# Re-timing of the mid-kernel schedule that streams later activation groups and FFN weight pieces into SBUF

A Trainium2 kernel in raw Bass for eight cores, reviewed for correctness before it was run.

## The reference

~~~python
import numpy as np
import jax
import jax.numpy as jnp
def _softmax(x, axis=-1):
    return jax.nn.softmax(x, axis=axis)
def _gelu(x):
    return jax.nn.gelu(x, approximate=True)
def _silu(x):
    return jax.nn.silu(x)
def _sigmoid(x):
    return jax.nn.sigmoid(x)
def _layernorm(x, axis=-1, eps=1e-5):
    m = jnp.mean(x, axis=axis, keepdims=True)
    v = jnp.var(x, axis=axis, keepdims=True)
    return (x - m) / jnp.sqrt(v + eps)
def _scatter_add(tgt, idx, src, axis=0):
    return tgt.at[idx].add(src)
def _segment_sum(src, seg, n):
    return jax.ops.segment_sum(src, seg, n)
kernel_name = 'mk_seq_postln_d1_jaxref_1024_683f3a'
def setup_inputs(seed: int = 0):
    np.random.seed(seed)
    _w = jnp.asarray
    def _L0_attn_setup():
        import jax, jax.numpy as jnp
        import numpy as np
        DIM = 1024
        NUM_HEADS = 16
        NUM_KV_HEADS = 2
        HEAD_DIM = DIM // NUM_HEADS
        REPEATS = NUM_HEADS // NUM_KV_HEADS
        WINDOW = 256
        HALF = WINDOW // 2
        BATCH, SEQ = (2, 2048)
        key = jax.random.key(seed)
        ks = jax.random.split(key, 9)
        sc = 1.0 / np.sqrt(DIM)
        return {'x': jax.random.normal(ks[0], (BATCH, SEQ, DIM), jnp.float32), 'Wq': jax.random.normal(ks[1], (DIM, NUM_HEADS * HEAD_DIM), jnp.float32) * sc, 'bq': jax.random.normal(ks[2], (NUM_HEADS * HEAD_DIM,), jnp.float32) * 0.01, 'Wk': jax.random.normal(ks[3], (DIM, NUM_KV_HEADS * HEAD_DIM), jnp.float32) * sc, 'bk': jax.random.normal(ks[4], (NUM_KV_HEADS * HEAD_DIM,), jnp.float32) * 0.01, 'Wv': jax.random.normal(ks[5], (DIM, NUM_KV_HEADS * HEAD_DIM), jnp.float32) * sc, 'bv': jax.random.normal(ks[6], (NUM_KV_HEADS * HEAD_DIM,), jnp.float32) * 0.01, 'Wo': jax.random.normal(ks[7], (DIM, DIM), jnp.float32) * sc, 'bo': jax.random.normal(ks[8], (DIM,), jnp.float32) * 0.01}
    _L0_attn_in = _L0_attn_setup()
    def _L0_ffn_setup():
        import jax, jax.numpy as jnp
        import numpy as np
        DIM = 1024
        def _reference_tuple_inner(x, W_r, W_k, W_v, mu_r, mu_k):
            B, T, C = x.shape
            x_prev = jnp.concatenate([jnp.zeros((B, 1, C), x.dtype), x[:, :-1, :]], axis=1)
            xr = mu_r * x + (1.0 - mu_r) * x_prev
            xk = mu_k * x + (1.0 - mu_k) * x_prev
            r = jax.nn.sigmoid(jnp.einsum('btc,dc->btd', xr, W_r))
            k = jnp.einsum('btc,dc->btd', xk, W_k)
            k_act = jnp.square(jax.nn.relu(k))
            out = r * jnp.einsum('btc,dc->btd', k_act, W_v)
            new_state = x[:, -1, :]
            return (out, new_state)
        key = jax.random.key(seed)
        ks = jax.random.split(key, 6)
        B, T, C = (8, 2048, DIM)
        x = jax.random.normal(ks[0], (B, T, C), dtype=jnp.float32)
        s = 1.0 / np.sqrt(C)
        W_r = jax.random.uniform(ks[1], (C, C), jnp.float32, -s, s)
        W_k = jax.random.uniform(ks[2], (C, C), jnp.float32, -s, s)
        W_v = jax.random.uniform(ks[3], (C, C), jnp.float32, -s, s)
        mu_r = jax.random.uniform(ks[4], (C,), jnp.float32)
        mu_k = jax.random.uniform(ks[5], (C,), jnp.float32)
        return {'x': x, 'W_r': W_r, 'W_k': W_k, 'W_v': W_v, 'mu_r': mu_r, 'mu_k': mu_k}
    _L0_ffn_in = _L0_ffn_setup()
    _d = {
        "L0_attn_x": _L0_attn_in["x"],
        "L0_attn_Wq": _L0_attn_in["Wq"],
        "L0_attn_bq": _L0_attn_in["bq"],
        "L0_attn_Wk": _L0_attn_in["Wk"],
        "L0_attn_bk": _L0_attn_in["bk"],
        "L0_attn_Wv": _L0_attn_in["Wv"],
        "L0_attn_bv": _L0_attn_in["bv"],
        "L0_attn_Wo": _L0_attn_in["Wo"],
        "L0_attn_bo": _L0_attn_in["bo"],
        "L0_ffn_W_r": _L0_ffn_in["W_r"],
        "L0_ffn_W_k": _L0_ffn_in["W_k"],
        "L0_ffn_W_v": _L0_ffn_in["W_v"],
        "L0_ffn_mu_r": _L0_ffn_in["mu_r"],
        "L0_ffn_mu_k": _L0_ffn_in["mu_k"],
    }
    _x0 = _d["L0_attn_x"]
    _d["L0_attn_x"] = jax.random.normal(jax.random.fold_in(jax.random.key(seed), 1), (4, 4096, 1024), dtype=_x0.dtype)
    del _x0
    return _d
def reference(L0_attn_x, L0_attn_Wq, L0_attn_bq, L0_attn_Wk, L0_attn_bk, L0_attn_Wv, L0_attn_bv, L0_attn_Wo, L0_attn_bo, L0_ffn_W_r, L0_ffn_W_k, L0_ffn_W_v, L0_ffn_mu_r, L0_ffn_mu_k):
    def _L0_attn_ref(x, Wq, bq, Wk, bk, Wv, bv, Wo, bo):
        import jax, jax.numpy as jnp
        import numpy as np
        DIM = 1024
        NUM_HEADS = 16
        NUM_KV_HEADS = 2
        HEAD_DIM = DIM // NUM_HEADS
        REPEATS = NUM_HEADS // NUM_KV_HEADS
        WINDOW = 256
        HALF = WINDOW // 2
        BATCH, SEQ = (2, 2048)
        b, s, _ = x.shape
        q = (x @ Wq + bq).reshape(b, s, NUM_HEADS, HEAD_DIM).transpose(0, 2, 1, 3)
        k = (x @ Wk + bk).reshape(b, s, NUM_KV_HEADS, HEAD_DIM).transpose(0, 2, 1, 3)
        v = (x @ Wv + bv).reshape(b, s, NUM_KV_HEADS, HEAD_DIM).transpose(0, 2, 1, 3)
        kp = jnp.pad(k, ((0, 0), (0, 0), (HALF, HALF), (0, 0)))
        vp = jnp.pad(v, ((0, 0), (0, 0), (HALF, HALF), (0, 0)))
        idx = jnp.arange(s)[:, None] + jnp.arange(WINDOW)[None, :]
        k_win = kp[:, :, idx]
        v_win = vp[:, :, idx]
        qg = q.reshape(b, NUM_KV_HEADS, REPEATS, s, HEAD_DIM)
        scores = jnp.einsum('bgrsd,bgswd->bgrsw', qg, k_win)
        probs = jax.nn.softmax(scores, axis=-1)
        out = jnp.einsum('bgrsw,bgswd->bgrsd', probs, v_win)
        out = out.reshape(b, NUM_HEADS, s, HEAD_DIM).transpose(0, 2, 1, 3).reshape(b, s, DIM)
        return out @ Wo + bo
    def _L0_ffn_ref(x, W_r, W_k, W_v, mu_r, mu_k):
        import jax, jax.numpy as jnp
        import numpy as np
        DIM = 1024
        def _reference_tuple_inner(x, W_r, W_k, W_v, mu_r, mu_k):
            B, T, C = x.shape
            x_prev = jnp.concatenate([jnp.zeros((B, 1, C), x.dtype), x[:, :-1, :]], axis=1)
            xr = mu_r * x + (1.0 - mu_r) * x_prev
            xk = mu_k * x + (1.0 - mu_k) * x_prev
            r = jax.nn.sigmoid(jnp.einsum('btc,dc->btd', xr, W_r))
            k = jnp.einsum('btc,dc->btd', xk, W_k)
            k_act = jnp.square(jax.nn.relu(k))
            out = r * jnp.einsum('btc,dc->btd', k_act, W_v)
            new_state = x[:, -1, :]
            return (out, new_state)
        return _reference_tuple_inner(x, W_r, W_k, W_v, mu_r, mu_k)[0]
    x = L0_attn_x
    x = _layernorm(x + _L0_attn_ref(x, L0_attn_Wq, L0_attn_bq, L0_attn_Wk, L0_attn_bk, L0_attn_Wv, L0_attn_bv, L0_attn_Wo, L0_attn_bo), axis=-1)
    x = _layernorm(x + _L0_ffn_ref(x, L0_ffn_W_r, L0_ffn_W_k, L0_ffn_W_v, L0_ffn_mu_r, L0_ffn_mu_k), axis=-1)
    return x
~~~

## The kernel before

This version passed the check below.

~~~python
import numpy as np
import concourse.bass as bass
import concourse.mybir as mybir
from concourse.bass_utils import run_bass_kernel_spmd
from contextlib import ExitStack
F32 = mybir.dt.float32
BF16 = mybir.dt.bfloat16
AF = mybir.ActivationFunctionType
ALU = mybir.AluOpType
D = 1024
KC = 8
B_ = 4
S = 4096
T = 2048
NT = 17
NB = 33
NKEY = 19
XC = 192 + T + 128
NP = 4 * NB
NH = 8
F0 = 60
FP = 13
NSLOT = F0 + FP * NH + 6
BIG = 1.0e30
XW = (384, 512, 512, 512, 448)
XO = (0, 384, 896, 1408, 1920)
QLO = (128, 0, 0, 0, 0)
QHI = (384, 512, 512, 512, 320)
GSLOT = (None, 4, 22, 36, 48)
BT = 11
def plan_units():
    units, slot_units = [], {n: [] for n in range(-1, NSLOT)}
    def put(n, u):
        slot_units[n].append(len(units))
        units.append(u)
    put(-1, ("K", 0, 0))
    for dc in range(3):
        put(-1, ("q", 0, dc))
    todo = {0: [("q", 0, 3), ("q", 0, 4)], 1: [("q", 0, 5), ("q", 0, 6)], 2: [("q", 0, 7), ("V", 0, 0)]}
    todo.update({3: [("W", 0, 0)], 4: [("W", 0, 1)]})
    for g in range(1, 5):
        free = [n for n in range(GSLOT[g], NSLOT) if n not in (15, 16, 18, 19)]
        us = [("K", g, 0), ("V", g, 0), ("W", g, 0), ("W", g, 1)] + [("q", g, dc) for dc in range(8)]
        for n, u in zip(free, us):
            todo.setdefault(n, []).append(u)
    ffn = [("k", j) for j in range(4)] + [(a, t, nh) for a in "rv" for t in range(2) for nh in range(2)]
    for n in range(NSLOT):
        for u in todo.get(n, ()):
            put(n, u)
        tau, i = divmod(n - 10, 8)
        if 1 <= tau < NT and i in (0, 1):
            put(n, ("o", tau, i))
        if n in (15, 16):
            put(n, ("o", 0, n - 15))
        b, i = divmod(n - 2, 4)
        if 0 <= b < BT and n > 2:
            if n == 3:
                put(n, ("T", 0, 0))
            put(n, ("Tt"[i % 2], b, i // 2))
        h, f = divmod(n - F0, FP)
        if 0 <= h < NH and f < 12:
            u = ffn[f]
            put(n, ("k", h, u[1]) if u[0] == "k" else (u[0], 2 * h + u[1], u[2]))
    return units, slot_units
UNITS, SLOT = plan_units()
INDEX = {u: k for k, u in enumerate(UNITS)}
def plan_rows():
    load = [1.0 * (n + 1 < NP) for n in range(NSLOT + 8)]
    for n in range(NSLOT):
        for u in SLOT[n]:
            load[n] += 0.5 * (UNITS[u][0] in BY_ACT)
            load[n + 1] += 0.5 * (UNITS[u][0] == "k")
    for b in range(NB):
        load[4 * b + 8] += 0.5
    def place(first, reach):
        n = min(range(first, first + reach), key=lambda m: load[m])
        load[n] += 1.1
        return n
    sq1, y, sq2, fin = [], [], [], []
    tau = r = 0
    while tau < NT or r < 2 * NH:
        first = 17 if tau == 0 else 8 * tau + 12
        second = F0 + FP * (r // 2) + 13 + r % 2
        if r == 2 * NH or (tau < NT and first <= second):
            tail = tau in (0, NT - 1)
            sq1.append(place(first, 1 if tail else 2))
            y.append(place(sq1[-1] + 2, 1 if tail else 2))
            tau += 1
        else:
            tail = r >= 2 * NH - 2
            sq2.append(place(max([second] + [m + 1 for m in sq2[-1:]]), 1 if tail else 3))
            fin.append(place(max([sq2[-1] + 2] + [m + 1 for m in fin[-1:]]), 1 if tail else 3))
            r += 1
    return sq1, y, sq2, fin
def plan_loads():
    order = [("x", 2, j) for j in range(2)] + [("kf", 0, j) for j in range(4)] + [("r", 0, 0)]
    order += [("x", 3, j) for j in range(2)] + [("r", 0, j) for j in range(1, 4)] + [("vf", 0, j) for j in range(4)]
    slots = {9 + 3 * i // 2: u for i, u in enumerate(order)}
    slots.update({36: ("x", 4, 0), 37: ("x", 4, 1)})
    return slots
LOADS = plan_loads()
BY_ACT = "KVqkrT"
SQ1, YOUT, SQ2, FIN = plan_rows()
def plan_mix():
    slots = {}
    for h in range(NH):
        n = max(F0 + FP * h - 12, YOUT[2 * h + 2] + 3)
        slots.setdefault(n, []).append(("d", h, 0))
        for c in range(8):
            slots.setdefault(n + 1 + c // 2, []).append(("k", h, c))
            slots.setdefault(n + (5 + c // 2 if c < 4 else 3 + c), []).append(("r", h, c))
    return slots
MIX = plan_mix()
def plan_y():
    slots = {}
    for tau in range(NT):
        h = max(tau - 1, 0) // 2
        free = max(F0 + FP * (h - 1) - 12, YOUT[2 * h] + 3) + 1 if h >= 1 else 0
        slots.setdefault(max(YOUT[tau] + 1, free), []).append(tau)
    return slots
YT = plan_y()
ACT_COUNT, DVE_COUNT = [], []
for _u in UNITS:
    ACT_COUNT.append((ACT_COUNT[-1] if ACT_COUNT else 0) + (_u[0] in BY_ACT))
    DVE_COUNT.append((DVE_COUNT[-1] if DVE_COUNT else 0) + (_u[0] not in BY_ACT))
def build_nc():
    nc = bass.Bass("TRN2", target_bir_lowering=False)
    st = ExitStack()
    def dram(name, shape, kind="ExternalInput"):
        return nc.dram_tensor(name, shape, F32, kind=kind)
    def sb(name, shape, dt=BF16):
        return st.enter_context(nc.sbuf_tensor(name, shape, dt))
    def sem(name):
        return st.enter_context(nc.semaphore(name))
    xt_in = [dram("xt%d" % g, [2, 128, 4, XW[g]]) for g in range(5)]
    xres = dram("xres", [NT * 128, D])
    wq_in = dram("wq", [4, 128, KC, 256])
    wk_in = dram("wk", [128, KC, 128])
    wv_in = dram("wv", [128, KC, 128])
    wo_in = dram("wo", [4, 128, 2, D])
    wr_in = dram("wr", [4, 128, 2, D])
    wkf_in = dram("wkf", [4, 128, 2, D])
    wvf_in = dram("wvf", [4, 128, 2, D])
    cols_in = dram("cols", [128, 32])
    bo_in = dram("bo", [128, D])
    mask_in = dram("mask", [128, 2, 64])
    ident_in = dram("ident", [128, 256])
    out = dram("out", [T, D], "ExternalOutput")
    bufx = sb("bufx", [128, 2, KC, 512])
    bufq = sb("bufq", [128, KC, D])
    w16k = sb("w16k", [128, KC, 128])
    w16v = sb("w16v", [128, KC, 128])
    w16o = sb("w16o", [128, KC, D])
    w16r = sb("w16r", [128, KC, D])
    w16kf = sb("w16kf", [128, KC, D])
    w16vf = sb("w16vf", [128, KC, D])
    qy = sb("qy", [128, NT, 8, 128])
    k16 = sb("k16", [128, XC])
    vt = sb("vt", [128, 64 + XC + 64])
    v16 = sb("v16", [128, 2, NKEY, 128])
    p16 = sb("p16", [128, 2, 2, 2, 2, 320])
    pt = sb("pt", [128, 2, 2, 2, 5, 128])
    ao = sb("ao", [128, 2, 8, 128])
    zx = sb("zx", [128, 2, D], F32)
    yT = sb("yT", [128, 2, KC, 272])
    zb = sb("zb", [128, 2, D], F32)
    junk = sb("junk", [128, D])
    mask = sb("mask_s", [128, 2, 64])
    ident = sb("ident_s", [128, 256])
    cols = sb("cols_s", [128, 32], F32)
    bkm = sb("bkm", [128, 4], F32)
    nmax = sb("nmax", [128, 4, 2], F32)
    sall = sb("sall", [128, 2, 8], F32)
    rall = sb("rall", [128, 2, 8], F32)
    st1 = sb("st1", [128, 2, 12], F32)
    st2 = sb("st2", [128, 2, 12], F32)
    mhalf = sb("mhalf", [128, 1], F32)
    psc = st.enter_context(nc.psum_tensor("psc", [128, 4, 512], F32))
    po = st.enter_context(nc.psum_tensor("po", [128, 512], F32))
    pm = st.enter_context(nc.psum_tensor("pm", [128, 3, 512], F32))
    pm16 = pm[:, :, :].bitcast(BF16)
    xt = [bufx[:, g % 2, :, :].rearrange("p a b -> p (a b)")[:, 0:KC * XW[g]].rearrange("p (a b) -> p a b", b=XW[g])
          for g in range(5)]
    krelu = vt[:, 0:1024].rearrange("p (a b) -> p a b", b=512)
    wq = [bufq[:, 2 * j:2 * j + 2, :].rearrange("p a (b c) -> p (a b) c", c=256) for j in range(4)]
    rows64, eye = ident[:, 0:128], ident[:, 128:256]
    qb = qy[:, :, :, :].rearrange("p t a b -> p (t a b)").rearrange("p (s a b) -> p s a b", a=8, b=64)
    xr = [bufx[:, 1 - h, 0:4, :].rearrange("p a (b c) -> p (a b) c", c=256) for h in range(2)]
    xk = [bufx[:, 1 - h, 4:8, :].rearrange("p a (b c) -> p (a b) c", c=256) for h in range(2)]
    kact = [bufq[:, 2 * h:2 * h + 2, :].rearrange("p a (b c) -> p (a b) c", c=256) for h in range(2)]
    th = [bufq[:, 4 + 2 * h:6 + 2 * h, :].bitcast(F32).rearrange("p a b -> p (a b)") for h in range(2)]
    bq_s, bk_s, bv_s = cols[:, 0:8], cols[:, 8:9], cols[:, 9:10]
    m_lo, m_hi = cols[:, 10:11], cols[:, 11:12]
    mur_s, muk_s = cols[:, 12:20], cols[:, 20:28]
    d_cols, d_mask, d_ident = sem("d_cols"), sem("d_mask"), sem("d_ident")
    d_bo = [sem("d_bo%d" % j) for j in range(2)]
    d_wk, d_wv, d_wo = sem("d_wk"), sem("d_wv"), sem("d_wo")
    d_wr, d_wkf, d_wvf = sem("d_wr"), sem("d_wkf"), sem("d_wvf")
    d_wq = [sem("d_wq%d" % j) for j in range(4)]
    d_xt = [sem("d_xt%d" % g) for g in range(5)]
    d_xres = [sem("d_xres%d" % j) for j in range(2)]
    d_out = [sem("d_out%d" % j) for j in range(2)]
    d_pt = [[sem("d_pt%d%d" % (r, j)) for j in range(2)] for r in range(2)]
    d_yT = [sem("d_yT%d" % j) for j in range(2)]
    s_qk, s_mm, s_av, s_lo = sem("s_qk"), sem("s_mm"), sem("s_av"), sem("s_lo")
    s_cst, s_mx, s_rc, s_nm = sem("s_cst"), sem("s_mx"), sem("s_rc"), sem("s_nm")
    s_ed, s_z2, s_pc, s_d, s_xk = sem("s_ed"), sem("s_z2"), sem("s_pc"), sem("s_d"), sem("s_xk")
    s_ka, s_oh, s_xr = sem("s_ka"), sem("s_oh"), sem("s_xr")
    s_ex, s_ea, s_ao, s_sq1 = sem("s_ex"), sem("s_ea"), sem("s_ao"), sem("s_sq1")
    s_y, s_sq2, s_o = sem("s_y"), sem("s_sq2"), sem("s_o")
    s_p, s_ln1, s_ln2 = sem("s_p"), sem("s_ln1"), sem("s_ln2")
    def group(column):
        return max(g for g in range(5) if XO[g] <= column)
    def key_group(b):
        return group(64 * b + 319)
    def value_group(b):
        return group(min(128 * (b // 2 + 2 + b % 2), XC - 1))
    def tensor(e):
        def qk(n):
            b, j = divmod(n, 4)
            if j == 0:
                e.wait_ge(s_ea, ACT_COUNT[INDEX[("K", key_group(b), 0)]])
            if b == 0 or 64 * b + 128 in XO:
                e.wait_ge(s_ea, ACT_COUNT[INDEX[("q", group(64 * b + 128), 2 * j + 1)]])
            if n >= 2:
                e.wait_ge(s_ex, n - 1)
            for g in range(2):
                e.matmul(psc[:, 2 * (n % 2) + g, 0:320],
                         qb[64 * g:64 * g + 64, b + 1, 2 * j:2 * j + 2, :],
                         k16[64 * g:64 * g + 64, 64 * b:64 * b + 320],
                         start=True, stop=False)
            for g in range(2):
                edges = psc[:, 2 * (n % 2) + g, 0:320].rearrange("p (c w) -> p c w", w=64)[:, 0:5:4, :]
                mm = e.matmul(edges, rows64[64 * g:64 * g + 64, :], mask[64 * g:64 * g + 64, :, :],
                              start=False, stop=True)
            mm.then_inc(s_qk, 1)
        def unit(u):
            kind, a, b = UNITS[u]
            bank = u % 3
            if u >= 3:
                if UNITS[u - 3][0] in BY_ACT:
                    e.wait_ge(s_ea, ACT_COUNT[u - 3])
                else:
                    e.wait_ge(s_ed, DVE_COUNT[u - 3])
            if kind in "Tt":
                g = "Tt".index(kind)
                if kind == "T":
                    e.wait_ge(s_nm, 2 * a + b + 1)
                src = p16[:, a % 2, b, g, :, :].rearrange("p s w -> p (s w)")
                for c in range(5):
                    mm = e.transpose(pm16[:, bank, 128 * c:128 * c + 128], src[:, 128 * c:128 * c + 128], eye)
            elif kind == "W":
                e.wait_ge(s_ea, ACT_COUNT[INDEX[("V", a, 0)]])
                if a == 0:
                    e.wait_ge(s_cst, 1)
                for c in range(-(-XW[a] // 128)):
                    lo = XO[a] + 64 - 64 * b + 128 * c
                    mm = e.transpose(pm16[:, bank, 128 * c:128 * c + 128], vt[:, lo:lo + 128], eye)
            elif kind in "KV":
                w, w_sem = (w16k, d_wk) if kind == "K" else (w16v, d_wv)
                if kind == "K":
                    e.wait_ge(d_xt[a], 32)
                if a == 0:
                    e.wait_ge(w_sem, 16)
                for kc in range(KC):
                    mm = e.matmul(pm[:, bank, 0:XW[a]], w[:, kc, :], xt[a][:, kc, :],
                                  start=(kc == 0), stop=(kc == KC - 1))
            elif kind == "q":
                if a == 0 and b % 2 == 0:
                    e.wait_ge(d_wq[b // 2], 16)
                for kc in range(KC):
                    mm = e.matmul(pm[:, bank, 0:QHI[a] - QLO[a]],
                                  wq[b // 2][:, kc, 128 * (b % 2):128 * (b % 2) + 128],
                                  xt[a][:, kc, QLO[a]:QHI[a]],
                                  start=(kc == 0), stop=(kc == KC - 1))
            elif kind == "o":
                if b == 0:
                    e.wait_ge(s_ao, 2 * a + 1)
                if a == 0 and b == 0:
                    e.wait_ge(s_cst, 1)
                if a == 0 and b == 0:
                    e.wait_ge(d_wo, 64)
                for kc in range(KC):
                    mm = e.matmul(pm[:, bank, :], ao[:, a % 2, kc, :], w16o[:, kc, 512 * b:512 * b + 512],
                                  start=(kc == 0), stop=(kc == KC - 1))
            elif kind == "k":
                if b == 0:
                    e.wait_ge(s_xk, 8 * a + 8)
                if a == 0 and b == 0:
                    e.wait_ge(d_wkf, 64)
                for j in range(2):
                    dc = 2 * b + j
                    for kc in range(KC):
                        mm = e.matmul(pm[:, bank, 256 * j:256 * j + 256],
                                      w16kf[:, kc, 128 * dc:128 * dc + 128],
                                      xk[a % 2][:, kc, :],
                                      start=(kc == 0), stop=(kc == KC - 1))
            elif kind == "r":
                if a % 2 == 0 and b == 0:
                    e.wait_ge(s_xr, 8 * (a // 2) + 8)
                if a == 0 and b == 0:
                    e.wait_ge(d_wr, 64)
                for kc in range(KC):
                    mm = e.matmul(pm[:, bank, :],
                                  xr[(a // 2) % 2][:, kc, 128 * (a % 2):128 * (a % 2) + 128],
                                  w16r[:, kc, 512 * b:512 * b + 512],
                                  start=(kc == 0), stop=(kc == KC - 1))
            else:
                if a % 2 == 0 and b == 0:
                    e.wait_ge(s_ka, 4 * (a // 2) + 4)
                if a == 0 and b == 0:
                    e.wait_ge(d_wvf, 64)
                for kc in range(KC):
                    mm = e.matmul(pm[:, bank, :],
                                  kact[(a // 2) % 2][:, kc, 128 * (a % 2):128 * (a % 2) + 128],
                                  w16vf[:, kc, 512 * b:512 * b + 512],
                                  start=(kc == 0), stop=(kc == KC - 1))
            mm.then_inc(s_mm, 1)
        def av(b):
            r, k = b % 2, b // 2
            if b < BT:
                e.wait_ge(s_ea, ACT_COUNT[INDEX[("T", b, 1)]])
                e.wait_ge(s_ed, DVE_COUNT[INDEX[("t", b, 1)]])
            else:
                e.wait_ge(d_pt[r][0], 16 * ((b - BT) // 2 + 1))
                e.wait_ge(d_pt[r][1], 16 * ((b - BT) // 2 + 1))
            e.wait_ge(s_ed, DVE_COUNT[INDEX[("W", value_group(b), 1)]])
            if b >= 1:
                e.wait_ge(s_ao, b)
            even = [(0, 64, 2, k + r + 2), (0, 128, 0, k + r), (0, 128, 1, k + r + 1)]
            odd = [(0, 128, 3, k + 1), (0, 128, 4, k + 2), (64, 128, 2, k)]
            for kind, parts in enumerate((even, odd)):
                for m, (lo, hi, c, vc) in enumerate(parts):
                    if lo == 64:
                        e.wait_ge(s_lo, b + 1)
                    for g in range(2):
                        mm = e.matmul(po[64 * g:64 * g + 64, :].rearrange("p (s k q) -> p k s q", k=2, q=128)[:, kind, :, :],
                                      v16[lo:hi, (b + kind) % 2, vc, 64 * g:64 * g + 64],
                                      pt[lo:hi, r, :, g, c, :],
                                      start=(m == 0), stop=(m == 2),
                                      tile_position=(lo, 64 * g), skip_group_check=True)
                    if hi == 64:
                        mm.then_inc(s_lo, 1)
            mm.then_inc(s_av, 1)
        for u in SLOT[-1]:
            unit(u)
        e.wait_ge(d_mask, 16)
        e.wait_ge(d_ident, 16)
        qk(0)
        for n in range(NSLOT):
            if n < 3:
                for u in SLOT[n]:
                    unit(u)
            if n + 1 < NP:
                qk(n + 1)
            if n >= 3:
                for u in SLOT[n]:
                    unit(u)
            b, i = divmod(n - 7, 4)
            if 0 <= b < NB and i == 0:
                av(b)
    def scalar(e):
        e.add_instruction(mybir.InstLoadActFuncSet(
            name=nc.get_next_instruction_name(), act_func_set_id=0, ins=[], outs=[]))
        def exp_step(n):
            b, j = divmod(n, 4)
            e.wait_ge(s_mx, n + 1)
            if 2 <= b < BT + 2 and j % 2 == 0:
                e.wait_ge(s_mm, INDEX[("t", b - 2, j // 2)] + 1)
            if b >= BT + 2 and j % 2 == 0:
                e.wait_ge(d_pt[b % 2][j // 2], 16 * ((b - BT) // 2))
            for g in range(2):
                a = e.activation(p16[:, b % 2, j // 2, g, j % 2, :], psc[:, 2 * (n % 2) + g, 0:320], AF.Exp,
                                 bias=nmax[:, n % 4, g:g + 1],
                                 accum_out=sall[:, b % 2, 2 * j + g:2 * j + g + 1])
            a.then_inc(s_ex, 1)
        def evac(u):
            kind, a, b = UNITS[u]
            if kind not in BY_ACT:
                return
            src = pm[:, u % 3, :]
            e.wait_ge(s_mm, u + 1)
            if kind == "T":
                if a >= 2:
                    e.wait_ge(s_av, a - 1)
                e.activation(pt[:, a % 2, b, 0, :, :], pm16[:, u % 3, 0:640].rearrange("p (c q) -> p c q", q=128),
                             AF.Copy).then_inc(s_ea, 1)
            elif kind in "KV":
                if a == 0 and kind == "K":
                    e.wait_ge(s_cst, 1)
                if kind == "K":
                    dst = k16[:, XO[a]:XO[a] + XW[a]]
                else:
                    dst = vt[:, 64 + XO[a]:64 + XO[a] + XW[a]]
                bias = bk_s if kind == "K" else bv_s
                edge = bkm[:, 0:2] if kind == "K" else bkm[:, 2:4]
                if a == 0:
                    e.activation(dst[:, 0:192], src[:, 0:192], AF.Identity, bias=edge[:, 0:1])
                    e.activation(dst[:, 192:384], src[:, 192:384], AF.Identity,
                                 bias=bias).then_inc(s_ea, 1)
                elif a == 4:
                    e.activation(dst[:, 0:320], src[:, 0:320], AF.Identity, bias=bias)
                    e.activation(dst[:, 320:448], src[:, 320:448], AF.Identity,
                                 bias=edge[:, 1:2]).then_inc(s_ea, 1)
                else:
                    e.activation(dst, src, AF.Identity, bias=bias).then_inc(s_ea, 1)
            elif kind == "q":
                w = QHI[a] - QLO[a]
                b0 = (XO[a] + QLO[a] - 128) // 64
                e.activation(qb[:, b0 + 1:b0 + 1 + w // 64, b, :],
                             src[:, 0:w].rearrange("p (t c) -> p t c", c=64),
                             AF.Identity, bias=bq_s[:, b:b + 1]).then_inc(s_ea, 1)
            elif kind == "k":
                if a == 0 and b == 0:
                    e.wait_ge(s_mm, INDEX[("W", 1, 1)] + 1)
                if 4 * a + b >= 2:
                    e.wait_ge(s_ka, 4 * a + b - 1)
                e.activation(krelu[:, b % 2, :], src, AF.Relu).then_inc(s_ea, 1)
            else:
                if a >= 2 and b == 0:
                    e.wait_ge(s_ed, DVE_COUNT[INDEX[("v", a - 2, 1)]])
                e.activation(th[a % 2][:, 512 * b:512 * b + 512], src, AF.Tanh,
                             scale=0.5).then_inc(s_ea, 1)
        def ao_out(b):
            tau, half = divmod(b + 1, 2)
            e.wait_ge(s_av, b + 1)
            if tau >= 2 and half == 0:
                e.wait_ge(s_mm, INDEX[("o", tau - 2, 1)] + 1)
            e.activation(ao[:, tau % 2, :, 64 * half:64 * half + 64],
                         po[:, :].rearrange("p (a q) -> p a q", q=64), AF.Copy).then_inc(s_ao, 1)
        def square(u):
            kind, a, b = UNITS[u]
            if kind != "k":
                return
            e.wait_ge(s_ea, ACT_COUNT[u])
            if a >= 2 and b == 0:
                e.wait_ge(s_mm, INDEX[("v", 2 * (a - 2) + 1, 1)] + 1)
            e.activation(kact[a % 2][:, 2 * b:2 * b + 2, :],
                         krelu[:, b % 2, :].rearrange("p (a b) -> p a b", b=256),
                         AF.Square).then_inc(s_ka, 1)
        def squares_1(tau):
            before = sum(1 for m in SQ2 if m < SQ1[tau])
            e.wait_ge(s_ed, DVE_COUNT[INDEX[("o", tau, 1)]])
            if tau >= 1:
                e.wait_ge(s_sq1, tau)
            if before >= 1:
                e.wait_ge(s_sq2, before)
            if tau >= 2:
                e.wait_ge(s_ln1, tau - 1)
            e.activation(junk[:, :], zx[:, tau % 2, :], AF.Square,
                         accum_out=st1[:, tau % 2, 2:3]).then_inc(s_sq1, 1)
        def rows_y(tau):
            e.wait_ge(s_ln1, tau + 1)
            e.activation(qy[:, tau, :, :].rearrange("p a b -> p (a b)"), zx[:, tau % 2, :],
                         AF.Identity, scale=st1[:, tau % 2, 8:9],
                         bias=st1[:, tau % 2, 9:10]).then_inc(s_y, 1)
        def squares_2(r):
            before = sum(1 for m in SQ1 if m <= SQ2[r])
            e.wait_ge(s_z2, r + 1)
            e.wait_ge(s_sq1, before)
            if r >= 1:
                e.wait_ge(s_sq2, r)
            if r >= 2:
                e.wait_ge(s_ln2, r - 1)
            if r < 2 * NH - 1:
                e.activation(junk[:, :], zb[:, r % 2, :], AF.Square,
                             accum_out=st2[:, r % 2, 2:3]).then_inc(s_sq2, 1)
                return
            e.activation(junk[:, 0:512], zb[:, r % 2, 0:512], AF.Square,
                         accum_out=st2[:, r % 2, 2:3]).then_inc(s_sq2, 1)
            e.wait_ge(s_z2, r + 2)
            e.activation(junk[:, 512:1024], zb[:, r % 2, 512:1024], AF.Square,
                         accum_out=st2[:, r % 2, 11:12]).then_inc(s_sq2, 1)
        def rows_out(r):
            cols_out = D if r < 2 * NH - 1 else 512
            e.wait_ge(s_ln2, r + 1)
            e.activation(zb[:, r % 2, 0:cols_out], zb[:, r % 2, 0:cols_out], AF.Identity,
                         scale=st2[:, r % 2, 8:9], bias=st2[:, r % 2, 9:10]).then_inc(s_o, 1)
        for u in SLOT[-1]:
            evac(u)
        exp_step(0)
        for n in range(NSLOT):
            if n < 3:
                for u in SLOT[n]:
                    evac(u)
            if n + 1 < NP:
                exp_step(n + 1)
            for u in SLOT[n - 1]:
                square(u)
            b, i = divmod(n - 8, 4)
            if 0 <= b < NB and i == 0:
                ao_out(b)
            if n in SQ1:
                squares_1(SQ1.index(n))
            if n in YOUT:
                rows_y(YOUT.index(n))
            if n in SQ2:
                squares_2(SQ2.index(n))
            if n in FIN:
                rows_out(FIN.index(n))
            if n >= 3:
                for u in SLOT[n]:
                    evac(u)
    def vector(e):
        e.memset(vt[:, 0:64], 0.0)
        e.memset(vt[:, 64 + XC:128 + XC], 0.0)
        e.memset(ao[:, 0, :, 0:64], 0.0)
        e.memset(mhalf[:, :], -0.5)
        e.wait_ge(d_cols, 16)
        e.tensor_tensor(bkm[:, 0:1], bk_s, m_lo, ALU.mult)
        e.tensor_tensor(bkm[:, 1:2], bk_s, m_hi, ALU.mult)
        e.tensor_tensor(bkm[:, 2:3], bv_s, m_lo, ALU.mult)
        e.tensor_tensor(bkm[:, 3:4], bv_s, m_hi, ALU.mult).then_inc(s_cst, 1)
        def max_step(n):
            e.wait_ge(s_qk, n + 1)
            e.tensor_reduce(nmax[:, n % 4, :], psc[:, 2 * (n % 2):2 * (n % 2) + 2, 0:320],
                            mybir.AxisListType.X, ALU.max, negate=True).then_inc(s_mx, 1)
        def normalise(b, pair):
            e.wait_ge(s_ex, 4 * b + 2 * pair + 2)
            e.reciprocal(rall[:, b % 2, 4 * pair:4 * pair + 4],
                         sall[:, b % 2, 4 * pair:4 * pair + 4]).then_inc(s_rc, 1)
            e.wait_ge(s_rc, 2 * b + pair + 1)
            for j in range(2):
                for g in range(2):
                    part = p16[:, b % 2, pair, g, j, :]
                    r = 4 * pair + 2 * j + g
                    t = e.tensor_scalar(part, part, rall[:, b % 2, r:r + 1], None, ALU.mult)
            t.then_inc(s_nm, 1)
        def evac(u):
            kind, a, b = UNITS[u]
            if kind in BY_ACT:
                return
            src = pm[:, u % 3, :]
            e.wait_ge(s_mm, u + 1)
            if kind == "t":
                if a >= 2:
                    e.wait_ge(s_av, a - 1)
                e.tensor_copy(pt[:, a % 2, b, 1, :, :],
                              pm16[:, u % 3, 0:640].rearrange("p (c q) -> p c q", q=128)).then_inc(s_ed, 1)
            elif kind == "W":
                chunks = -(-XW[a] // 128)
                e.tensor_copy(v16[:, b, XO[a] // 128:XO[a] // 128 + chunks, :],
                              pm16[:, u % 3, 0:128 * chunks].rearrange("p (c q) -> p c q", q=128)).then_inc(s_ed, 1)
            elif kind == "o":
                z = zx[:, a % 2, 512 * b:512 * b + 512]
                if b == 0:
                    e.wait_ge(d_xres[a % 2], 16 * (a // 2 + 1))
                    if a >= 2:
                        e.wait_ge(s_ln1, a - 1)
                e.scalar_tensor_tensor(z, src, 1.0, z, ALU.mult, ALU.add,
                                       accum_out=st1[:, a % 2, b:b + 1]).then_inc(s_ed, 1)
            else:
                e.wait_ge(s_ea, ACT_COUNT[INDEX[("r", a, b)]])
                if a >= 2 and b == 0:
                    e.wait_ge(d_out[a % 2], 16 * (a // 2))
                e.scalar_tensor_tensor(zb[:, a % 2, 512 * b:512 * b + 512],
                                       th[a % 2][:, 512 * b:512 * b + 512], 1.0, src,
                                       ALU.add, ALU.mult).then_inc(s_ed, 1)
        def second_sum(r):
            e.wait_ge(s_ed, DVE_COUNT[INDEX[("v", r, 1)]])
            if r >= 2:
                e.wait_ge(s_ln2, r - 1)
            e.scalar_tensor_tensor(zb[:, r % 2, :], zb[:, r % 2, :], 0.5,
                                   qy[:, r + 1, :, :].rearrange("p a b -> p (a b)"),
                                   ALU.mult, ALU.add,
                                   accum_out=st2[:, r % 2, 0:1]).then_inc(s_z2, 1)
        def second_sum_half(half):
            r = 2 * NH - 1
            e.wait_ge(s_ed, DVE_COUNT[INDEX[("v", r, half)]])
            if half == 0:
                e.wait_ge(s_ln2, r - 1)
            z = zb[:, r % 2, 512 * half:512 * half + 512]
            e.scalar_tensor_tensor(z, z, 0.5, qy[:, r + 1, 4 * half:4 * half + 4, :].rearrange("p a b -> p (a b)"),
                                   ALU.mult, ALU.add,
                                   accum_out=st2[:, r % 2, half:half + 1]).then_inc(s_z2, 1)
        def shift_diff(h):
            par = h % 2
            e.wait_ge(d_yT[par], 16 * (2 * (h // 2) + 2 + par))
            if h == 0:
                e.wait_ge(d_yT[1], 16)
            if h < 2:
                e.wait_ge(s_mm, INDEX[("q", 3 + h, 7)] + 1)
            e.tensor_copy(yT[:, par, :, 15:16], yT[:, 1 - par, :, 271:272]).then_inc(s_pc, 1)
            if h >= 2:
                e.wait_ge(s_mm, INDEX[("r", 2 * (h - 2) + 1, 1)] + 1)
            e.wait_ge(s_pc, h + 1)
            e.tensor_tensor(xr[par][:, :, :], yT[:, par, :, 16:272], yT[:, par, :, 15:271],
                            ALU.subtract).then_inc(s_d, 1)
        def mix_k(h, c):
            par = h % 2
            if c == 0:
                e.wait_ge(s_d, h + 1)
            e.scalar_tensor_tensor(xk[par][:, c, :], xr[par][:, c, :], muk_s[:, c:c + 1],
                                   yT[:, par, c, 15:271], ALU.mult, ALU.add).then_inc(s_xk, 1)
        def mix_r(h, c):
            par = h % 2
            e.scalar_tensor_tensor(xr[par][:, c, :], xr[par][:, c, :], mur_s[:, c:c + 1],
                                   yT[:, par, c, 15:271], ALU.mult, ALU.add).then_inc(s_xr, 1)
        max_step(0)
        for n in range(NSLOT):
            if n + 1 < NP:
                max_step(n + 1)
            b, i = divmod(n - 1, 4)
            if 0 <= b < NB and i in (0, 2):
                normalise(b, i // 2)
            h, i = divmod(n - F0 - 12, FP)
            if 0 <= h < NH - 1 and i in (0, 1):
                second_sum(2 * h + i)
            for u in SLOT[n - 1]:
                kind, r, half = UNITS[u]
                if kind == "v" and r == 2 * NH - 1:
                    second_sum_half(half)
                elif kind == "v" and r == 2 * NH - 2 and half == 1:
                    second_sum(r)
            for kind, h, c in MIX.get(n, ()):
                if kind == "d":
                    shift_diff(h)
                elif kind == "k":
                    mix_k(h, c)
                else:
                    mix_r(h, c)
            for u in SLOT[n]:
                evac(u)
        r = 2 * NH - 1
        e.wait_ge(s_ln2, r + 1)
        e.tensor_scalar(zb[:, r % 2, 512:1024], zb[:, r % 2, 512:1024], st2[:, r % 2, 8:9], st2[:, r % 2, 9:10],
                        ALU.mult, ALU.add).then_inc(s_oh, 1)
    def gpsimd(e):
        def x_piece(g, j):
            e.dma_start(xt[g][:, 4 * j:4 * j + 4, :], xt_in[g].ap()[j]).then_inc(d_xt[g], 16)
        def wq_piece(j):
            e.dma_start(wq[j], wq_in.ap()[j]).then_inc(d_wq[j], 16)
        def add_xres(tau):
            e.wait_ge(d_bo[tau % 2], 16 * (tau // 2 + 1))
            e.dma_start(zx[:, tau % 2, :], xres.ap()[128 * tau:128 * tau + 128, :],
                        accum_op=ALU.add).then_inc(d_xres[tau % 2], 16)
        def wo_piece(j):
            e.dma_start(w16o[:, 2 * j:2 * j + 2, :], wo_in.ap()[j]).then_inc(d_wo, 16)
        def wkf_piece(j):
            e.dma_start(w16kf[:, 2 * j:2 * j + 2, :], wkf_in.ap()[j]).then_inc(d_wkf, 16)
        def wr_piece(j):
            e.dma_start(w16r[:, 2 * j:2 * j + 2, :], wr_in.ap()[j]).then_inc(d_wr, 16)
        def wvf_piece(j):
            e.dma_start(w16vf[:, 2 * j:2 * j + 2, :], wvf_in.ap()[j]).then_inc(d_wvf, 16)
        e.dma_start(w16k[:, :, :], wk_in.ap()).then_inc(d_wk, 16)
        for j in range(2):
            x_piece(0, j)
        e.wait_ge(d_wk, 16)
        wq_piece(0)
        e.dma_start(mask[:, :, :], mask_in.ap()).then_inc(d_mask, 16)
        e.dma_start(ident[:, :], ident_in.ap()).then_inc(d_ident, 16)
        wq_piece(1)
        e.wait_ge(d_xt[0], 32)
        wq_piece(2)
        e.wait_ge(d_wq[0], 16)
        wq_piece(3)
        e.wait_ge(d_wq[1], 16)
        e.dma_start(w16v[:, :, :], wv_in.ap()).then_inc(d_wv, 16)
        for j in range(2):
            x_piece(1, j)
        e.wait_ge(d_wq[2], 16)
        wo_piece(0)
        e.wait_ge(d_wq[3], 16)
        wo_piece(1)
        e.wait_ge(d_xt[1], 32)
        wo_piece(2)
        wo_piece(3)
        for j in range(2):
            add_xres(j)
        def small(ins, s=s_p):
            nonlocal n_p
            n_p += 1
            ins.then_inc(s, 1)
            e.wait_ge(s_p, n_p)
        n_p = 0
        def mean(stat, two):
            total = stat[:, 0:1]
            if two:
                small(e.tensor_tensor(stat[:, 3:4], stat[:, 0:1], stat[:, 1:2], ALU.add))
                total = stat[:, 3:4]
            small(e.tensor_scalar(stat[:, 4:5], total, -1.0 / D, 0.0, ALU.mult, ALU.add))
            small(e.tensor_scalar(stat[:, 5:6], stat[:, 4:5], stat[:, 4:5], 1e-5, ALU.mult, ALU.subtract))
        def scale(stat, two, masked, done):
            total = stat[:, 2:3]
            if two:
                small(e.tensor_tensor(stat[:, 6:7], stat[:, 2:3], stat[:, 11:12], ALU.add))
                total = stat[:, 6:7]
            small(e.tensor_scalar(stat[:, 7:8], total, 1.0 / D, stat[:, 5:6], ALU.mult, ALU.subtract))
            if masked:
                small(e.tensor_tensor(stat[:, 10:11], stat[:, 7:8], mhalf[:, :], ALU.pow))
                small(e.tensor_tensor(stat[:, 8:9], stat[:, 10:11], m_lo, ALU.mult))
            else:
                small(e.tensor_tensor(stat[:, 8:9], stat[:, 7:8], mhalf[:, :], ALU.pow))
            e.tensor_tensor(stat[:, 9:10], stat[:, 4:5], stat[:, 8:9], ALU.mult).then_inc(done, 1)
        e.wait_ge(s_cst, 1)
        for n in range(NSLOT):
            if n - 1 in SQ1:
                tau = SQ1.index(n - 1)
                e.wait_ge(s_ed, DVE_COUNT[INDEX[("o", tau, 1)]])
                mean(st1[:, tau % 2, :], True)
                e.wait_ge(s_sq1, tau + 1)
                scale(st1[:, tau % 2, :], False, tau == 0, s_ln1)
            if n - 4 in YOUT[:NT - 2]:
                add_xres(YOUT.index(n - 4) + 2)
            if n in LOADS:
                kind, g, j = LOADS[n]
                e.wait_ge(s_ex, n)
                if kind == "x":
                    if j == 0:
                        e.wait_ge(s_mm, INDEX[("q", g - 2, 7)] + 1)
                    x_piece(g, j)
                elif kind == "kf":
                    wkf_piece(j)
                elif kind == "r":
                    wr_piece(j)
                else:
                    wvf_piece(j)
            if n - 1 in SQ2:
                r = SQ2.index(n - 1)
                last = r == 2 * NH - 1
                e.wait_ge(s_z2, r + 1 + last)
                mean(st2[:, r % 2, :], last)
                e.wait_ge(s_sq2, r + 1 + last)
                scale(st2[:, r % 2, :], last, False, s_ln2)
    def sync(e):
        e.dma_start(cols[:, :], cols_in.ap()).then_inc(d_cols, 16)
        e.wait_ge(d_xt[1], 32)
        for j in range(2):
            e.dma_start(zx[:, j, :], bo_in.ap()).then_inc(d_bo[j], 16)
        def p_transpose(b, pair):
            r = b % 2
            e.wait_ge(s_nm, 2 * b + pair + 1)
            e.wait_ge(s_av, b - 1)
            if b >= BT + 2:
                e.wait_ge(d_pt[r][pair], 16 * ((b - BT) // 2))
            e.dma_start(pt[:, r, pair, :, :, :].rearrange("p g c q -> p (g c) q"),
                        p16[:, r, pair, :, :, :].rearrange("p g s w -> p (g s w)"),
                        transpose=True).then_inc(d_pt[r][pair], 16)
        def y_transpose(tau, par, col, before):
            e.wait_ge(s_y, tau + 1)
            if before >= 1:
                e.wait_ge(d_yT[par], 16 * before)
            e.dma_start(yT[:, par, :, 16 + col:144 + col], qy[:, tau, :, :],
                        transpose=True).then_inc(d_yT[par], 16)
        for n in range(NSLOT):
            b, j = divmod(n - 1, 4)
            if BT <= b < NB and j in (0, 2):
                p_transpose(b, j // 2)
            for tau in YT.get(n, ()):
                if tau == 0:
                    y_transpose(0, 1, 128, 0)
                    continue
                h, half = divmod(tau - 1, 2)
                par = h % 2
                if half == 0 and h >= 1:
                    e.wait_ge(s_pc, h)
                y_transpose(tau, par, 128 * half, 2 * (h // 2) + par + half)
            if n - 1 in YOUT[:NT - 2]:
                tau = YOUT.index(n - 1)
                e.wait_ge(s_y, tau + 1)
                e.dma_start(zx[:, tau % 2, :], bo_in.ap()).then_inc(d_bo[tau % 2], 16)
            if n - 1 in FIN:
                r = FIN.index(n - 1)
                e.wait_ge(s_o, r + 1)
                if r >= 2:
                    e.wait_ge(d_out[r % 2], 16 * (r // 2))
                if r < 2 * NH - 1:
                    e.dma_start(out.ap()[128 * r:128 * r + 128, :], zb[:, r % 2, :]) \
                        .then_inc(d_out[r % 2], 16)
                    continue
                e.dma_start(out.ap()[128 * r:128 * r + 128, 0:512], zb[:, r % 2, 0:512]) \
                    .then_inc(d_out[r % 2], 16)
                e.wait_ge(s_oh, 1)
                e.dma_start(out.ap()[128 * r:128 * r + 128, 512:1024], zb[:, r % 2, 512:1024]) \
                    .then_inc(d_out[r % 2], 16)
        e.wait_ge(d_out[0], 16 * NH)
        e.wait_ge(d_out[1], 16 * (NH + 1))
    with nc.Block() as block:
        @block.sync
        def _(e):
            sync(e)
        @block.gpsimd
        def _(e):
            gpsimd(e)
        @block.tensor
        def _(e):
            tensor(e)
        @block.scalar
        def _(e):
            scalar(e)
        @block.vector
        def _(e):
            vector(e)
    st.close()
    nc.finalize()
    return nc
_NC_CACHE = None
def _get_nc():
    global _NC_CACHE
    if _NC_CACHE is None:
        _NC_CACHE = build_nc()
    return _NC_CACHE
def _by_chunks(w):
    return np.ascontiguousarray(w.reshape(4, 2, 128, w.shape[1]).transpose(0, 2, 1, 3))
def _rows_first(w):
    n = w.shape[1]
    return np.ascontiguousarray(w.reshape(KC, 128, n).transpose(1, 0, 2))
def _host_inputs(L0_attn_x, L0_attn_Wq, L0_attn_bq, L0_attn_Wk, L0_attn_bk,
                 L0_attn_Wv, L0_attn_bv, L0_attn_Wo, L0_attn_bo,
                 L0_ffn_W_r, L0_ffn_W_k, L0_ffn_W_v, L0_ffn_mu_r, L0_ffn_mu_k):
    x = np.ascontiguousarray(np.asarray(L0_attn_x, dtype=np.float32))
    heads = np.array([h for i in range(8) for h in (i, 8 + i)])
    order = (heads[:, None] * 64 + np.arange(64)[None, :]).reshape(-1)
    wq = _rows_first(np.asarray(L0_attn_Wq, np.float32)[:, order])
    r = np.arange(128)[:, None] % 64
    w = np.arange(64)[None, :]
    mask = np.stack([np.where(w >= r, 0.0, -BIG), np.where(w < r, 0.0, -BIG)], 1).astype(np.float32)
    shared = dict(
        wq=np.ascontiguousarray(wq.reshape(128, KC, 4, 256).transpose(2, 0, 1, 3)),
        wk=_rows_first(np.asarray(L0_attn_Wk, np.float32)),
        wv=_rows_first(np.asarray(L0_attn_Wv, np.float32)),
        wo=_by_chunks(np.asarray(L0_attn_Wo, np.float32)[order, :]),
        wr=_by_chunks(np.asarray(L0_ffn_W_r, np.float32).T),
        wkf=_by_chunks(np.asarray(L0_ffn_W_k, np.float32).T),
        wvf=_by_chunks(np.asarray(L0_ffn_W_v, np.float32).T),
        bo=np.ascontiguousarray(np.tile(np.asarray(L0_attn_bo, np.float32).reshape(1, D), (128, 1))),
        mask=mask,
        ident=np.concatenate([np.tile(np.eye(64, dtype=np.float32), (2, 2)),
                              np.eye(128, dtype=np.float32)], 1),
    )
    bq = np.asarray(L0_attn_bq, np.float32)[order].reshape(8, 128).T
    in_maps = []
    for core in range(8):
        b, h = divmod(core, 2)
        t0 = h * T
        lo = t0 - 192
        xp = np.zeros((XC, D), dtype=np.float32)
        s_lo, s_hi = max(lo, 0), min(lo + XC, S)
        xp[s_lo - lo:s_hi - lo, :] = x[b, s_lo:s_hi, :]
        xT = np.ascontiguousarray(xp.T).reshape(KC, 128, XC).transpose(1, 0, 2)
        cols = np.zeros((128, 32), dtype=np.float32)
        cols[:, 0:8] = bq
        cols[:, 8] = np.asarray(L0_attn_bk, np.float32)
        cols[:, 9] = np.asarray(L0_attn_bv, np.float32)
        cols[:, 10] = 0.0 if h == 0 else 1.0
        cols[:, 11] = 1.0 if h == 0 else 0.0
        cols[:, 12:20] = np.asarray(L0_ffn_mu_r, np.float32).reshape(8, 128).T
        cols[:, 20:28] = np.asarray(L0_ffn_mu_k, np.float32).reshape(8, 128).T
        m = dict(shared)
        for g in range(5):
            xg = xT[:, :, XO[g]:XO[g] + XW[g]].reshape(128, 2, 4, XW[g])
            m["xt%d" % g] = np.ascontiguousarray(xg.transpose(1, 0, 2, 3))
        m["xres"] = np.ascontiguousarray(xp[64:64 + NT * 128, :])
        m["cols"] = cols
        in_maps.append(m)
    return in_maps
def kernel(**inputs):
    in_maps = _host_inputs(**inputs)
    nc = _get_nc()
    res = run_bass_kernel_spmd(nc, in_maps, core_ids=list(range(8)))
    full = np.empty((B_, S, D), dtype=np.float32)
    for core in range(8):
        b, h = divmod(core, 2)
        full[b, h * T:(h + 1) * T, :] = np.asarray(res.results[core]["out"])
    return full
~~~

## The change

The load plan assigns each remaining activation piece and FFN weight piece to a slot of the main loop, and the GpSimd queue issues it once the softmax of that slot is under way. The new plan keeps the first seven loads where they were and moves the later ones six slots back, so that group 3 of x and the remaining `W_r` and `W_v` pieces no longer crowd the early attention slots. Group 4 of x stays at slots 36 and 37, and the last `W_v` piece follows at slot 39. All pieces are still meant to arrive well before the FFN units that read them.

~~~diff
--- before.py
+++ after.py
@@ -94,10 +94,10 @@
     return sq1, y, sq2, fin
 def plan_loads():
     order = [("x", 2, j) for j in range(2)] + [("kf", 0, j) for j in range(4)] + [("r", 0, 0)]
     order += [("x", 3, j) for j in range(2)] + [("r", 0, j) for j in range(1, 4)] + [("vf", 0, j) for j in range(4)]
-    slots = {9 + 3 * i // 2: u for i, u in enumerate(order)}
-    slots.update({36: ("x", 4, 0), 37: ("x", 4, 1)})
+    slots = {(9 if i < 7 else 15) + 3 * i // 2 - (i == 15): u for i, u in enumerate(order[:-1])}
+    slots.update({36: ("x", 4, 0), 37: ("x", 4, 1), 39: order[-1]})
     return slots
 LOADS = plan_loads()
 BY_ACT = "KVqkrT"
 SQ1, YOUT, SQ2, FIN = plan_rows()
~~~

## The check

The check is the build for the chip, then a run in the instruction-level simulator with its race detector on. The run must end, and the outputs must be finite and agree with the reference within bounds. The ways it can end:

A. it passes
B. a data race: two accesses to the same memory (SBUF, PSUM or DRAM) that nothing orders, a PSUM bank conflict among them
C. a semaphore race: a wait that different increments can meet, or an increment or clear that is not ordered with a wait and can change what the wait sees
D. deadlock or hang: instructions wait on each other for ever, whether the build finds the cycle, the simulator stops, or the run times out
E. NaN or inf turns up in an output or on the way
F. wrong values: finite, but they differ from the reference by more than the check allows
G. a read of memory that was never written or still holds another tile's data, or an access out of bounds
H. the build refuses the kernel: no space, an operand or instruction that the hardware rules do not allow, or a check of the builder such as low-precision accumulation
I. the chip stops the program with an error

## The review, before the run

Only `plan_loads` changes. Its result, `LOADS`, is read only in `gpsimd`, under `if n in LOADS:`, which issues one DMA per dictionary key. The risks are therefore the set of keys, the completion counts that follow from it, and the reuse of `bufx`.

**The keys, worked out.** `order` holds 16 entries: x2 (2), kf (4), r0, x3 (2), r1 to r3, vf0 to vf3. The comprehension runs over `order[:-1]`, so i goes from 0 to 14 and the term `- (i == 15)` never applies.
- i = 0..6: slots 9, 10, 12, 13, 15, 16, 18, as before (x2, kf0 to kf3, r0).
- i = 7, 8: 15+10 = 25 and 15+12 = 27 (x3).
- i = 9, 10, 11: 28, 30, 31 (r1, r2, r3).
- i = 12, 13: 33, 34 (vf0, vf1).
- i = 14: 15 + 42//2 = 36 (vf2).

The next line is `slots.update({36: ("x", 4, 0), 37: ("x", 4, 1), 39: order[-1]})`. Key 36 is already taken by `("vf", 0, 2)`, and `update` replaces it. The dictionary ends with 17 entries where 18 loads are needed. `("vf", 0, 2)` is in no slot, and no other code calls `wvf_piece`.

**`d_wvf`, increments against waits.** `wvf_piece` adds 16 per call. The calls are now vf0 (33), vf1 (34) and vf3 (39), so the semaphore stops at 48. The tensor engine executes `e.wait_ge(d_wvf, 64)` before unit `("v", 0, 0)`. In `ffn` that unit has index 8, so it sits in slot F0 + 8 = 68. Nothing can raise the count from 48 to 64, so the PE queue stops there for good.

**Who follows.** In slot 68 PE has already issued `qk(69)`, but it never increments `s_mm` for the v unit. The vector engine waits in `evac` for `s_mm >= u + 1`. ScalarE reaches `exp_step(70)` and waits on `s_mx` for 71. GpSimd and sync are left on statistics, y or output semaphores that these engines no longer raise, and the final `d_out` waits cannot be met.

**Could the missing piece show another way first?** `w16vf[:, 4:6, :]` is never written, but every read of `w16vf` lies behind the wait for 64. No unwritten read, NaN or wrong value can come before the stall.

**Other counts.**
- `d_wkf`: four pieces, 64, wait 64. Safe.
- `d_wr`: four pieces at 18, 28, 30, 31, giving 64 well before its first use in slot 64. Safe.
- `d_xt[2]`, `d_xt[3]`, `d_xt[4]`: two pieces each, 32, matching `e.wait_ge(d_xt[a], 32)`. Safe.

**`bufx` reuse.** x3 overwrites the half that held group 1. `e.wait_ge(s_mm, INDEX[("q", g - 2, 7)] + 1)` still precedes its j = 0 piece, and `("q", 1, 7)` is in slot 17. x4 likewise waits for `("q", 2, 7)` in slot 33. Piece j = 1 follows on the same queue after that wait. Safe.

**Lateness of x3.** `("K", 3, 0)` is in slot 36 and x3 is issued at 25 and 27. The wait on `s_ex` for 25 or 27 needs no group 3 data, so no cycle arises there.

**Weight destinations.** `w16r` and `w16vf` have no earlier users, so moving their loads creates no new overlap. The semaphore waits ask for the full total, so several DMAs sharing one semaphore are harmless here.

**Build.** Shapes, allocations and instructions are unchanged. One DMA is simply absent.

The place that deserves the least trust is key 36, written by the comprehension and then again by `update`.

Chances: A 2%, B 1%, C 1%, D 93%, E 0.5%, F 0.5%, G 1%, H 0.5%, I 0.5%.

Forecast: D

## The result

The version deadlocked.

~~~text
DeadlockException: Deadlock detected!
simulate(): machine quiescent with 5 timeline(s) still parked — deadlock:
  core 0 I-129: parked on SemWait { wait: SyncWait { sync_type: semaphore, id: 137, ant_name: Some("s_nm"), wait_mode: sem_ge_imm, wait_value: Some(35), wait_reg: None }, receive_overhead_ns: 0 }
  core 0 I-2579: parked on SemWait { wait: SyncWait { sync_type: semaphore, id: 110, ant_name: Some("d_wvf"), wait_mode: sem_ge_imm, wait_value: Some(64), wait_reg: None }, receive_overhead_ns: 12 }
  core 0 I-4925: parked on SemWait { wait: SyncWait { sync_type: semaphore, id: 135, ant_name: Some("s_mx"), wait_mode: sem_ge_imm, wait_value: Some(71), wait_reg: None }, receive_overhead_ns: 4 }
  core 0 I-539: parked on SemWait { wait: SyncWait { sync_type: semaphore, id: 149, ant_name: Some("s_sq1"), wait_mode: sem_ge_imm, wait_value: Some(8), wait_reg: None }, receive_overhead_ns: 8 }
  core 0 I-6139: parked on SemWait { wait: SyncWait { sync_type: semaphore, id: 131, ant_name: Some("s_mm"), wait_mode: sem_ge_imm, wait_value: Some(129), wait_reg: None }, receive_overhead_ns: 11 }
  Core 0: PE is stuck at I-2579 (EventSemaphore, just before kernel.py:314): d_wvf (Sem110) is 48 and must be >= 64. Everything found on this core that adds to it has run; PL I-484 (DMACopy, kernel.py:644) is the last in program order.
  Core 0: SP is stuck at I-129 (EventSemaphore, just before kernel.py:736): s_nm (Sem137) is 34 and must be >= 35. DVE I-6150 (TensorScalarPtr, kernel.py:527) would add 1, but comes 11 instructions after I-6139, where DVE is stuck; 31 more instructions would add to it.
  Core 0: PL is stuck at I-539 (EventSemaphore, just before kernel.py:688): s_sq1 (Sem149) is 7 and must be >= 8. ACT I-4932 (Activation, kernel.py:450) would add 1, but comes 7 instructions after I-4925, where ACT is stuck; 9 more instructions would add to it.
  Core 0: DVE is stuck at I-6139 (EventSemaphore, just before kernel.py:556): s_mm (Sem131) is 128 and must be >= 129. PE I-2587 (Matmult, kernel.py:314) would add 1, but comes 8 instructions after I-2579, where PE is stuck; 105 more instructions would add to it.
  Core 0: ACT is stuck at I-4925 (EventSemaphore, just before kernel.py:373): s_mx (Sem135) is 70 and must be >= 71. DVE I-6143 (TensorReduce, kernel.py:516) would add 1, but comes 4 instructions after I-6139, where DVE is stuck; 61 more instructions would add to it.
~~~

## The repair

A later version passed the same check. Against the failing version:

~~~diff
--- before.py
+++ after.py
@@ -95,8 +95,9 @@
 def plan_loads():
     order = [("x", 2, j) for j in range(2)] + [("kf", 0, j) for j in range(4)] + [("r", 0, 0)]
     order += [("x", 3, j) for j in range(2)] + [("r", 0, j) for j in range(1, 4)] + [("vf", 0, j) for j in range(4)]
-    slots = {(9 if i < 7 else 15) + 3 * i // 2 - (i == 15): u for i, u in enumerate(order[:-1])}
-    slots.update({36: ("x", 4, 0), 37: ("x", 4, 1), 39: order[-1]})
+    at = (9, 10, 12, 13, 15, 16, 18, 25, 26, 28, 29, 31, 32, 34, 35, 39)
+    slots = dict(zip(at, order))
+    slots.update({36: ("x", 4, 0), 37: ("x", 4, 1)})
     return slots
 LOADS = plan_loads()
 BY_ACT = "KVqkrT"
~~~

## Why

**The fault.** Two lines of `plan_loads` give the same dictionary key to two loads:

`slots = {(9 if i < 7 else 15) + 3 * i // 2 - (i == 15): u for i, u in enumerate(order[:-1])}`
`slots.update({36: ("x", 4, 0), 37: ("x", 4, 1), 39: order[-1]})`

For i = 14 the key is 15 + 42 // 2 = 36, and `order[14]` is `("vf", 0, 2)`. The `update` then writes `("x", 4, 0)` under 36, and Python replaces the value without an error. `LOADS` holds 17 entries for 18 loads.

The kernel before had keys up to 31 (9 + 45 // 2), so its keys 36 and 37 collided with nothing. The term `- (i == 15)` has no effect, because `order[:-1]` ends at i = 14.

**The arithmetic.** GpSimd issues one DMA per key through `if n in LOADS:`, and only `wvf_piece` raises `d_wvf`, by 16 a call. The calls that remain are pieces 0, 1 and 3, in slots 33, 34 and 39, which makes 48. The tensor engine's first v unit executes `e.wait_ge(d_wvf, 64)`. The tool reports exactly this: "d_wvf (Sem110) is 48 and must be >= 64. Everything found on this core that adds to it has run".

**The order of events.** `("v", 0, 0)` is entry 8 of `ffn`, so it sits in slot F0 + 8 = 68. The other four engines wait on increments that come after a stopped instruction.
- PE is stuck at I-2579. Its increment of `s_mm`, I-2587, comes 8 instructions later.
- DVE has run `max_step(69)` in slot 68 and is stuck in `evac` at I-6139, where `s_mm` is 128 and must be 129. Its next `s_mx` increment, I-6143, belongs to `max_step(70)` in slot 69.
- ACT is stuck in slot 69, in `exp_step(70)`, waiting for `s_mx` 71. The `s_sq1` increment I-4932 comes 7 instructions after that wait.
- PL waits for `s_sq1` 8, which is `tau + 1` for tau = 7, so its holder is ACT.
- SP waits for `s_nm` 35. That is `2 * b + pair + 1` with b = 17 and pair = 0, in slot 69. Its holder is DVE's I-6150, 11 instructions after I-6139.

This is a chain and not a cycle. Its root is a wait whose missing increment exists nowhere in the program.

**The repair.** The line `at = (9, 10, 12, 13, 15, 16, 18, 25, 26, 28, 29, 31, 32, 34, 35, 39)` lists 16 distinct slots, none of them 36 or 37. `slots = dict(zip(at, order))` pairs them with all 16 entries of `order`. What matters is that `("vf", 0, 2)` now has slot 35, so `d_wvf` reaches 64. This cures the fault, since the missing quarter of `w16vf` is really loaded.

The other moved slots are spacing only: `("x", 3, 1)` from 27 to 26, `("r", 0, 2)` from 30 to 29, and `("vf", 0, 0)` from 33 to 32. Listing slot 39 in `at` instead of in `update` changes nothing. Moving only `("vf", 0, 2)` to the free slot 35 should be enough (not run).

Lowering the wait to 48 would not mend the fault. The v matmuls would then read `w16vf[:, 4:6, :]`, which nothing writes (not run).

No run separates the single moved load from the rest of the re-timing. The runs print no run times, so they do not show what the re-timing gained.

## On a chip

A chip would hang as well: the semaphore would stay at 48, the wait for 64 could never be met, and the execute would time out. This rests on the code, and on the Trainium skill's page "Debugging Trainium Hangs", which names an unsatisfiable semaphore wait as a usual cause of a kernel-level hang; no chip run is shown.

## The review in hindsight

The review was right, and the deciding step was to write out every key of the new dictionary: "i = 14: 15 + 42//2 = 36 (vf2)", set beside the `update` that writes 36 again. Counting `wvf_piece` calls then gave 48 against 64, the exact numbers in the tool message. It also placed the stop in slot 68 and predicted ACT's wait on `s_mx` for 71, both of which the run bears out. It closed the rival outcome of an unwritten read correctly, since every read of `w16vf` lies behind the wait.

One detail was loose: "GpSimd and sync are left on statistics, y or output semaphores". GpSimd did stop on a statistics semaphore, `s_sq1`, but sync stopped on `s_nm`. In slot 69 the sync loop calls `p_transpose(17, 0)`, whose first wait is `e.wait_ge(s_nm, 2 * b + pair + 1)`. This does not affect the forecast.

## What to carry to other kernels

When a schedule is a dictionary keyed by slot, write out all the keys after a re-timing and compare the number of entries with the number of jobs. A comprehension or an `update` that hits a used key drops a job silently. Then multiply the calls that remain by their increment and set the product against each full-count wait: here 3 × 16 = 48 against 64. In a deadlock report, look first for the waiter of which the tool says that everything adding to its semaphore has run; here the other four waiters only followed from it.
